# Tail of the gating phase rewritten as explicit per-engine sequences on Pool, ScalarE and VectorE

A Trainium2 kernel in raw Bass, reviewed for correctness before it was run.

## The reference

~~~python
import numpy as np
import jax
import jax.numpy as jnp
def _softmax(x, axis=-1):
    return jax.nn.softmax(x, axis=axis)
def _gelu(x):
    return jax.nn.gelu(x, approximate=True)
def _silu(x):
    return jax.nn.silu(x)
def _sigmoid(x):
    return jax.nn.sigmoid(x)
def _layernorm(x, axis=-1, eps=1e-05):
    m = jnp.mean(x, axis=axis, keepdims=True)
    v = jnp.var(x, axis=axis, keepdims=True)
    return (x - m) / jnp.sqrt(v + eps)
def _scatter_add(tgt, idx, src, axis=0):
    return tgt.at[idx].add(src)
def _segment_sum(src, seg, n):
    return jax.ops.segment_sum(src, seg, n)
kernel_name = 'mk_adj_ffn_d1_adj_r2_445327'
def setup_inputs(seed: int=0):
    np.random.seed(seed)
    _w = jnp.asarray
    def _rec_inputs():
        import jax
        import jax.numpy as jnp
        _gk = jax.random.key(seed)
        x = -0.0002928 + 1 * jax.random.normal(jax.random.fold_in(_gk, 1), (4096, 256), jnp.float32)
        _a = jax.random.bernoulli(jax.random.fold_in(_gk, 2), 0.00390625, (4096, 4096))
        _a = jnp.logical_or(_a, jnp.swapaxes(_a, -1, -2))
        _a = jnp.logical_or(_a, jnp.eye(4096, dtype=bool))
        adj = _a.astype(jnp.int32)
        return (x, adj)
    x, adj = _rec_inputs()
    def _L0_gnn_setup():
        import jax, jax.numpy as jnp
        import numpy as np
        N, D_IN, D_OUT = (4096, 256, 256)
        key = jax.random.key(seed)
        ks = jax.random.split(key, 8)
        scale_in = 1.0 / np.sqrt(D_IN)
        scale_cat = 1.0 / np.sqrt(2 * D_OUT)
        return {'x': jax.random.normal(ks[0], (N, D_IN), dtype=jnp.float32), 'adj': jax.random.randint(ks[1], (N, N), 0, 2, dtype=jnp.int32), 'W_self': jax.random.uniform(ks[2], (D_IN, D_OUT), jnp.float32, -scale_in, scale_in), 'b_self': jax.random.uniform(ks[3], (D_OUT,), jnp.float32, -scale_in, scale_in), 'W_nb': jax.random.uniform(ks[4], (D_IN, D_OUT), jnp.float32, -scale_in, scale_in), 'b_nb': jax.random.uniform(ks[5], (D_OUT,), jnp.float32, -scale_in, scale_in), 'W_comb': jax.random.uniform(ks[6], (2 * D_OUT, D_OUT), jnp.float32, -scale_cat, scale_cat), 'b_comb': jax.random.uniform(ks[7], (D_OUT,), jnp.float32, -scale_cat, scale_cat)}
    _L0_gnn_all = _L0_gnn_setup()
    _L0_gnn_in = {k: v for k, v in _L0_gnn_all.items() if k in ('W_self', 'b_self', 'W_nb', 'b_nb', 'W_comb', 'b_comb')}
    del _L0_gnn_all
    def _L0_ffn_setup():
        import jax, jax.numpy as jnp
        import numpy as np
        B, T, D = (4, 1024, 256)
        E, H, K = (8, 256, 2)
        key = jax.random.key(seed)
        ks = jax.random.split(key, 8)
        s_in = 1.0 / np.sqrt(D)
        s_h = 1.0 / np.sqrt(H)
        return {'x': jax.random.normal(ks[0], (B, T, D), dtype=jnp.float32), 'Wg': jax.random.uniform(ks[1], (D, E), jnp.float32, -s_in, s_in), 'bg': jax.random.uniform(ks[2], (E,), jnp.float32, -s_in, s_in), 'W1': jax.random.uniform(ks[3], (E, D, H), jnp.float32, -s_in, s_in), 'b1': jax.random.uniform(ks[4], (E, H), jnp.float32, -s_in, s_in), 'W2': jax.random.uniform(ks[5], (E, H, H), jnp.float32, -s_h, s_h), 'b2': jax.random.uniform(ks[6], (E, H), jnp.float32, -s_h, s_h)}
    _L0_ffn_all = _L0_ffn_setup()
    _L0_ffn_in = {k: v for k, v in _L0_ffn_all.items() if k in ('Wg', 'bg', 'W1', 'b1', 'W2', 'b2')}
    del _L0_ffn_all
    return {'x': x, 'adj': adj, 'L0_gnn_W_self': _L0_gnn_in['W_self'], 'L0_gnn_b_self': _L0_gnn_in['b_self'], 'L0_gnn_W_nb': _L0_gnn_in['W_nb'], 'L0_gnn_b_nb': _L0_gnn_in['b_nb'], 'L0_gnn_W_comb': _L0_gnn_in['W_comb'], 'L0_gnn_b_comb': _L0_gnn_in['b_comb'], 'L0_ffn_Wg': _L0_ffn_in['Wg'], 'L0_ffn_bg': _L0_ffn_in['bg'], 'L0_ffn_W1': _L0_ffn_in['W1'], 'L0_ffn_b1': _L0_ffn_in['b1'], 'L0_ffn_W2': _L0_ffn_in['W2'], 'L0_ffn_b2': _L0_ffn_in['b2']}
def reference(x, adj, L0_gnn_W_self, L0_gnn_b_self, L0_gnn_W_nb, L0_gnn_b_nb, L0_gnn_W_comb, L0_gnn_b_comb, L0_ffn_Wg, L0_ffn_bg, L0_ffn_W1, L0_ffn_b1, L0_ffn_W2, L0_ffn_b2):
    import jax
    import jax.numpy as jnp
    def _L0_gnn_ref(x, adj, W_self, b_self, W_nb, b_nb, W_comb, b_comb):
        import jax, jax.numpy as jnp
        import numpy as np
        N, D_IN, D_OUT = (4096, 256, 256)
        mask = (adj > 0).astype(x.dtype)
        deg = jnp.sum(mask, axis=1, keepdims=True)
        agg = mask @ x / jnp.maximum(deg, 1.0)
        self_f = x @ W_self + b_self
        nb_f = agg @ W_nb + b_nb
        combined = jnp.concatenate([self_f, nb_f], axis=-1)
        out = combined @ W_comb + b_comb
        return jax.nn.relu(out)
    def _L0_ffn_ref(x, Wg, bg, W1, b1, W2, b2):
        import jax, jax.numpy as jnp
        import numpy as np
        B, T, D = (4, 1024, 256)
        E, H, K = (8, 256, 2)
        Bx, Tx, Dx = x.shape
        xf = x.reshape(-1, Dx)
        logits = xf @ Wg + bg
        topk_scores, topk_idx = jax.lax.top_k(logits, K)
        topk_w = jax.nn.softmax(topk_scores, axis=-1)
        h = jax.nn.gelu(jnp.einsum('nd,edh->neh', xf, W1) + b1, approximate=False)
        y = jnp.einsum('neh,ehf->nef', h, W2) + b2
        sel = jnp.take_along_axis(y, topk_idx[:, :, None], axis=1)
        out = jnp.sum(topk_w[:, :, None] * sel, axis=1)
        return out.reshape(Bx, Tx, -1)
    x = x + _L0_gnn_ref(_layernorm(x, axis=-1), adj, L0_gnn_W_self, L0_gnn_b_self, L0_gnn_W_nb, L0_gnn_b_nb, L0_gnn_W_comb, L0_gnn_b_comb)
    x = x + _L0_ffn_ref(_layernorm(x, axis=-1)[None], L0_ffn_Wg, L0_ffn_bg, L0_ffn_W1, L0_ffn_b1, L0_ffn_W2, L0_ffn_b2)[0]
    return x
_drawn_inputs = setup_inputs
def setup_inputs(seed=0):
    import zlib
    import numpy as np
    out = dict(_drawn_inputs(seed))
    spreads = {}
    factors = {'L0_gnn_b_self': 4.018, 'L0_gnn_b_nb': 3.623, 'L0_ffn_b1': 6.471}
    for name, (base, spread) in spreads.items():
        noise = np.random.default_rng([zlib.crc32(name.encode()), seed]).standard_normal(out[name].shape)
        drawn = base * np.exp(spread * noise) if base else spread * noise
        out[name] = jnp.asarray(drawn.astype(out[name].dtype))
    for name, factor in factors.items():
        out[name] = (out[name] * factor).astype(out[name].dtype)
    return out
~~~

## The kernel before

This version passed the check below.

Parts that the change does not touch are left out, as marked.

~~~python
import math
from contextlib import ExitStack
import concourse.bass as bass
from concourse import mybir
ALU = mybir.AluOpType
ACT = mybir.ActivationFunctionType
AX = mybir.AxisListType
F32 = mybir.dt.float32
F16 = mybir.dt.float16
F8 = mybir.dt.float8e4
BF16 = mybir.dt.bfloat16
I32 = mybir.dt.int32
U32 = mybir.dt.uint32
P = 128
Q = 32
G = P // Q
EPS = 1e-5
XS = 2.0 ** 11
def gnn_moe_kernel(nc, x, adj, W_self, b_self, W_nb, b_nb, W_comb, b_comb, Wg, bg, W1, b1, W2, b2, out):
    N, D = x.shape
    E, _, H = W1.shape
    NT = N // P
    B = 4
    NG = NT // B
    KT = D // P
    NQ = N // G
    TT = 2 * P
    CAP = N + TT
    ET = (2 * N + E * (TT - 1)) // TT
    EA = -(-(N - E * (TT - 1)) // TT)
    EB = ET - EA
    DUM = ET - 2 * N // TT
    ROWS = E * CAP + DUM * TT
    RW = D + 4
    TOK, EXP0, W0, DW = D, D + 1, D + 2, D + 3
    SEG = NG // 2 + 1
    RUNS = SEG * E
# ... lines 38 to 40 left out
    xs_dram = nc.dram_tensor("dispatched", (ROWS, RW), F32, kind="Internal").ap()
    yp_dram = nc.dram_tensor("pair_out", (2 * N, D), F32, kind="Internal").ap()
# ... lines 43 to 47 left out
    with ExitStack() as ctx:
        def sb(name, shape, dt):
            return ctx.enter_context(nc.sbuf_tensor(name, shape, dt))
        def sem(name):
            return ctx.enter_context(nc.semaphore(name))
        bank = [ctx.enter_context(nc.psum_tensor(f"bank{i}", [P, 512], F32)) for i in range(8)]
# ... lines 54 to 134 left out
        NQT = N // TT
# ... lines 136 to 149 left out
        RY, RE, GT = 8, 16, 4
# ... lines 151 to 172 left out
        ZR = 8
# ... lines 174 to 180 left out
        R = 8
# ... lines 182 to 190 left out
        Y = len(yin)
# ... lines 192 to 249 left out
        class Chain:
            def __init__(self, eng, s, base):
                self.eng, self.s, self.base, self.n = eng, s, base, 0
            def __call__(self, ins):
                self.n += 1
                ins.then_inc(self.s, 1)
                self.eng.wait_ge(self.s, self.base + self.n)
        def flat(a, t):
            return a[:, at(t), :].rearrange("p o n -> p (o n)")
        def spread(a, n=B):
            return a[:, :].rearrange("p (o e) -> p o e", o=1).to_broadcast((P, n, E))
        def at(t, n=1):
            return slice(t, t + n) if isinstance(t, int) else bass.ds(t, n)
        def div(t, u, known, lag, n):
            return (known - lag) // n if known is not None else (unroll[0] // n) * kreg[0] + (u - lag) // n
        kreg, unroll = [None], [B]
        X1, NORM, LOGIT, HOT, SLOT = 3, 4, 5, 9, 11
        PT, PL, PR = 2, 3, 8
        EMAX, ESCALE, ESPLIT, PM = 3, 4, 5, 2
        GATE_STEPS = NT + SLOT - B + 1
        def steps(eng, step, peel, end, total=None, tail=0):
            run(eng, step, None, end)
        def run(eng, step, loops, end, n=B, done=0):
            for t in range(done, end):
                step(t, t, t)
        LAST_RANKS, EARLY_PE, EARLY_DVE = NT + PR - B, 1, 1
        TAB1 = EA
        def live(known, lag, total=None):
            total = NT if total is None else total
            return known is None or 0 <= known - lag < total
        def write_pad(eng, e):
            row = eng.value_load(padrow[0:1, e:e + 1], min_val=0, max_val=ROWS - TT)
            eng.dma_start(xs_dram[bass.ds(row, TT), :].rearrange("(p s) n -> p s n", s=2),
                          pad[:, :, :].to_broadcast((P, 2, RW))).then_inc(s_padw, 16)
        WARM = 52
        OWN, PAIRS, AHEAD = 2 * B, NT // 2, 5
        UNIT = 2.0 ** -19
# ... lines 287 to 290 left out
        def pair(ps):
            return ps[:, :].rearrange("p (a d) -> p a d", a=2)
        def x_row(t):
            return rows_f[:, at(t), 0:D].rearrange("p o d -> p (o d)")
        MASKS, HELD = (1, 4, 7, 10, 13), 4
# ... lines 296 to 306 left out
        STATS = {0: 4, 2: 5, 3: 6, 5: 7}
        CONSTS = (1, 4, 7, 10, 13, 16)
# ... lines 309 to 318 left out
        XCUT = (0, 1, 2, 4, 6, NG)
# ... lines 320 to 324 left out
        def write_half(eng, h):
            eng.wait_ge(s_o2, NG + h)
            t = NT - B + h * B // 2
            for g in range(G):
                eng.dma_start(out_v[g, NG - 1, :, h * B // 2 * D:(h + 1) * B // 2 * D],
                              x_sb[Q * g:Q * g + Q, t:t + B // 2, :].rearrange("p e d -> p (e d)")).then_inc(s_out, 16)
        def apart(eng):
            eng.nop(nofuse=True)
        block = ctx.enter_context(nc.Block())
        @block.sync
        def _(sp):
# ... lines 336 to 363 left out
            def load_rows(t):
# ... lines 365 to 382 left out
                if t == R - 1:
                    sp.wait_ge(s_mm, NT)
                    sp.dma_start(b2_bc[:, :, :].rearrange("p e n -> p (e n)"),
                                 b2.rearrange("(o e) n -> o (e n)", o=1).to_broadcast((P, E * H))).then_inc(s_b2, 16)
# ... lines 387 to 398 left out
            def write_out(k):
                sp.wait_ge(s_o2, k + 1)
                for g in range(G):
                    sp.dma_start(out_v[g, k], x_sb[Q * g:Q * g + Q, B * k:B * k + B, :].rearrange("p e d -> p (e d)")).then_inc(s_out, 16)
            for t in range(ET):
                load_rows(t)
# ... lines 405 to 414 left out
        def _(pool):
            gp = nc.gpsimd
            gp.iota(diff[:, :], [[1, P]], base=0, channel_multiplier=-1).then_inc(s_io, 1)
            gp.memset(mhalf[:, :], -0.5).then_inc(s_io, 1)
            for w, b_ in enumerate((b_self, b_nb)):
                pool.dma_start(bcol[:, w, :], b_.rearrange("(t p) -> p t", p=P), allow_slow_non_contiguous=True).then_inc(s_bcol, 16)
            small = dict(channel_multiplier=0, allow_small_or_imprecise_dtypes=True)
            gp.iota(iota8[:, :], [[1, E]], base=0, **small).then_inc(s_io, 1)
            gp.iota(region[:, 0, :], [[CAP, E + 1]], base=0, **small).then_inc(s_io, 1)
            gp.iota(q256[:, :], [[TT, NQT]], base=0, **small).then_inc(s_iot, 1)
            gp.iota(tio[:, :], [[1, EA]], base=0, **small).then_inc(s_iot, 1)
            gp.iota(tileP[:, :], [[0, 1]], base=0, channel_multiplier=TT, allow_small_or_imprecise_dtypes=True).then_inc(s_iot, 1)
            gp.memset(ebase[:, :, :], math.e).then_inc(s_eb, 1)
            gp.iota(row32[:, :, TOK:TOK + 1], [[2 * B * P, NG], [2, B], [0, 1]], base=0, channel_multiplier=2 * B).then_inc(s_io, 1)
            pool.wait_ge(s_io, 5)
            gp.memset(pad[:, :, :], 0.0).then_inc(s_pad, 1)
            pool.wait_ge(s_pad, 1)
            gp.iota(pad32[:, TOK:TOK + 1], [[0, 1]], base=2 * N, channel_multiplier=1).then_inc(s_pad, 1)
            pool.wait_ge(s_pad, 2)
            for g in range(G):
                if g:
                    pool.wait_ge(s_gi, g)
                gp.iota(gidx[Q * g:Q * g + Q, :], [[0, 1]], base=g, channel_multiplier=4 * B).then_inc(s_gi, 1)
            pool.wait_ge(s_gi, G)
            def rstd(k):
                pool.wait_ge(s_ve, k + 1)
                gp.tensor_tensor(rs[:, at(B * k, B)], ve[:, at(B * k, B)], mhalf[:, :], ALU.pow).then_inc(s_rs, 1)
                pool.wait_ge(s_rs, k + 1)
                gp.tensor_tensor(nbx[:, at(B * k, B)], mean[:, at(B * k, B)], rs[:, at(B * k, B)], ALU.mult).then_inc(s_nb, 1)
            def gather(t):
                s = 2 * (t % 2) + 1
                if t >= 2:
                    pool.wait_ge(s_mA, t - 1)
                for b in (2, 3):
                    gp.indirect_dma_start(
                        out=stage[:, s, b - 2, :], out_offset=None, in_=adj_q[:, :],
                        in_offset=bass.IndirectOffsetOnAxis(ap=gidx[:, 0:1], axis=0),
                        element_offset=(b * NQ + t // B * P + t % B) * N).then_inc(s_adj[s], 16)
            def dispatch(t):
                pool.wait_ge(s_lo2, t + 1)
                pool.wait_ge(s_hi2, t + 1)
                pool.wait_ge(s_slot, t // B + 1)
                for c in range(2):
                    gp.indirect_dma_start(
                        out=xs_dram[:, :], out_offset=bass.IndirectOffsetOnAxis(ap=slot[:, t, c:c + 1], axis=0),
                        in_=rows_f[:, t, :], in_offset=None).then_inc(s_sc[t // (NT // 2)], 16)
            def powers_of_e(k):
                if k == 0:
                    pool.wait_ge(s_eb, 1)
                pool.wait_ge(s_gap, k + 1)
                gp.tensor_tensor(egap[:, :, :], ebase[:, :, :], dgap[:, :, :], ALU.pow).then_inc(s_pow, 1)
            def normalise(t):
                gp.tensor_scalar(x_row(t), flat(x_sb, t), rs[:, at(t)], nbx[:, at(t)], ALU.mult, ALU.add).then_inc(s_xhP, 1)
            def self_and_const(k):
                if k == 0:
                    pool.wait_ge(s_cb, 1)
                pool.wait_ge(s_self, 2 * k + 2)
                gp.tensor_tensor(rows_f[:, at(B * k, B), 0:D], rows_f[:, at(B * k, B), 0:D],
                                 const_bc[:, :].rearrange("p (o d) -> p o d", o=1).to_broadcast((P, B, D)), ALU.add).then_inc(s_sfc, 1)
            for k in range(NG):
                rstd(k)
                if k == 1:
                    gather(0)
                if k >= OWN // B:
                    pool.wait_ge(s_nb, k + 1)
                    for t in range(B * k, B * k + B):
                        normalise(t)
                if k in (2, 4, 5, 7):
                    gather((2, 4, 5, 7).index(k) + 1)
            gather(5)
            pool.dma_start(b1c[:, :, :], b1.rearrange("e (t p) -> p e t", p=P), allow_slow_non_contiguous=True).then_inc(s_b12, 16)
            self_and_const(0)
            gather(6)
            self_and_const(1)
            LAST_POWERS = NT + X1
            sent = 0
            for s in range(GATE_STEPS + 1):
                if s > HOT and s % B == (HOT + 1) % B and (s - HOT) // B < NG - 1:
                    powers_of_e((s - HOT) // B)
                if s == LAST_POWERS:
                    powers_of_e(NG - 1)
                if 0 <= s - X1 < NT:
                    t = s - X1
                    pool.wait_ge(s_ve2, t + 1)
                    gp.tensor_tensor(rs[:, t:t + 1], ve[:, t:t + 1], mhalf[:, 0:1], ALU.pow).then_inc(s_rs2, 1)
                    pool.wait_ge(s_rs2, t + 1)
                    gp.tensor_scalar(nb2[:, t:t + 1], mv2[:, t % B, 0:1], rs[:, t:t + 1], -1.0, ALU.mult, ALU.mult).then_inc(s_nb2, 1)
                m = made_in(s)
                if m is not None and m + 2 < NT:
                    gather(m + 2)
                if s in CONSTS:
                    self_and_const(2 + CONSTS.index(s))
                for _ in range(1 if s < NT - B else 2):
                    if sent < B * ((s - SLOT + (s == LAST_POWERS - 1)) // B + 1):
                        dispatch(sent)
                        sent += 1
            def scatter(t):
                a = t % RY
                pool.wait_ge(s_idc, t // GT + 1)
                pool.wait_ge(s_gt, t + 1)
                for s in range(2):
                    gp.indirect_dma_start(
                        out=yp_dram[:, :], out_offset=bass.IndirectOffsetOnAxis(ap=enum[:, t % RE, s:s + 1], axis=0),
                        in_=ysb[:, a, s, :], in_offset=None, bounds_check=2 * N - 1, oob_is_err=False).then_inc(s_ysc[a], 16)
            for t in range(ET):
                scatter(t)
        @block.scalar
        def _(act):
            sc = nc.scalar
            act.dma_start(wraw[:, 2:4].rearrange("p w t n -> p (w t) n"),
                          W_comb.rearrange("(t p) n -> p t n", p=P)).then_inc(s_w, 16)
# ... lines 526 to 537 left out
            def normalise(k):
                act.wait_ge(s_nb, k + 1)
                for t in range(B * k, B * k + B):
                    sc.activation(x_row(t), flat(x_sb, t), ACT.Identity, bias=nbx[:, at(t)], scale=rs[:, at(t)]).then_inc(s_xhA, 1)
            def zt_hi(i):
                act.wait_ge(s_ztp, i + 1)
                if i >= ZR:
                    act.wait_ge(s_sp, i - ZR + 1)
                sc.copy(zT[:, i % ZR, 0].rearrange("p q n -> p (q n)"), zps[i % 3][:, :]).then_inc(s_zth, 1)
            def load_expert(k):
                if k:
# ... lines 549 to 551 left out
            for w in range(2):
                act.wait_ge(s_wtp, w + 1)
                sc.copy(wT[:, w].rearrange("p t n -> p (t n)"), wps[w][:, :]).then_inc(s_wtc, 1)
            normalise(0)
            zt_hi(0)
            zt_hi(1)
            act.wait_ge(s_scw, 2)
            for w in range(KT):
                sc.activation(wf[:, 0, w, :], fold[w][:, :], ACT.Copy, scale=scw[:, 0:1]).then_inc(s_wfh, 1)
            normalise(1)
            for i in range(PAIRS):
                act.wait_ge(s_up, i + 1)
                sc.activation(z_hi[:, at(2 * i, 2), 0:D], pair(ups[i % 2]), ACT.Copy, scale=UNIT).then_inc(s_uh, 1)
                act.wait_ge(s_sp, i + 1)
                sc.activation(rows_f[:, at(2 * i, 2), 0:D], pair(sps[i % 2]), ACT.Copy, scale=scw[:, 2:3]).then_inc(s_self, 1)
                for j in zt_behind(i):
                    zt_hi(j)
                if i in MASKS:
                    t = MASKS.index(i)
                    masks(t, t, t)
            load_expert(0)
            def main_step(t, u, known):
                if live(known, NORM):
                    i = t - NORM
                    act.wait_ge(s_nb2, i + 1)
                    if i >= 2:
                        act.wait_ge(s_lo2, i - 1)
                    apart(act)
                    sc.activation(xh[:, (u - NORM) % 2, :], flat(x_sb, i), ACT.Identity, bias=nb2[:, at(i)], scale=rs[:, at(i)]).then_inc(s_xh2, 1)
                    act.wait_ge(s_xh2, i + 1)
                    apart(act)
                    sc.copy(row16[:, at(i), 0:D].rearrange("p o d -> p (o d)"), xh[:, (u - NORM) % 2, :]).then_inc(s_hi2, 1)
                if live(known, LOGIT):
                    act.wait_ge(s_tp2, t - LOGIT + 1)
                    if known is None or known - LOGIT >= 1:
                        act.wait_ge(s_lgp, t - LOGIT)
                    apart(act)
                    sc.copy(xT[:, :], tp2[:, :]).then_inc(s_xT2, 1)
                if u % B == ESPLIT % B and live(known, ESPLIT):
                    expert_hi(div(t, u, known, ESPLIT, B))
                m = made_in(t)
                if m is not None:
                    masks(m, m, m)
                if t >= ESPLIT and (t - ESPLIT) % B == 0 and (t - ESPLIT) // B < E - 1:
                    load_expert((t - ESPLIT) // B + 1)
            def expert_hi(k):
                act.wait_ge(s_es, k + 1)
                for w in range(2):
                    sc.activation(w12[:, at(k), w, 0].rearrange("p o t n -> p (o t n)"), wst[:, w].rearrange("p t n -> p (t n)"),
                                  ACT.Copy, scale=s12[:, w:w + 1]).then_inc(s_eh, 1)
            steps(act, main_step, 3, NT + LOGIT, tail=1)
            sc.activation(unused[:, :], m100[:, :], ACT.Gelu)
            def gate_rows(j):
                a = j % RY
                act.wait_ge(s_ey, j + 1)
                act.wait_ge(s_idc, j // GT + 1)
                apart(act)
                for s in range(2):
                    last = sc.activation(ysb[:, a, s, :], ysb[:, a, s, :], ACT.Copy, scale=gate[:, j % RE, s:s + 1])
                last.then_inc(s_gt, 1)
            def expert_step(t, u, known):
                if known == TAB1:
                    act.wait_ge(s_tab, 4)
                ex = act.value_load(tab[0:1, 1, at(t)], min_val=0, max_val=E - 1)
                if known is None or known >= 2:
                    act.wait_ge(s_elo, t - 1)
                for h in range(KT):
                    act.wait_ge(s_ehp, 2 * t + h + 1)
                    sc.activation(ehid[:, u % 2, h, :], hps[2 * (u % 2) + h][:, 0:TT], ACT.Gelu,
                                  bias=b1c[:, bass.ds(ex, 1), h], scale=sc1[:, bass.ds(ex, 1)]).then_inc(s_eg, 1)
                act.wait_ge(s_eg, 2 * t + 2)
                if known is None or known >= 2:
                    act.wait_ge(s_eyp, t - 1)
                sc.activation(ehl[:, u % 2, 0].rearrange("p t n -> p (t n)"), ehid[:, u % 2].rearrange("p t n -> p (t n)"),
                              ACT.Copy, scale=shs[:, bass.ds(ex, 1)]).then_inc(s_ehi, 1)
                if t >= GATED:
                    gate_rows(t - GATED)
            GATED = 2
# ... lines 630 to 636 left out
        def _(dve):
            v = nc.vector
            def stats_a(k):
                for e in range(B):
                    v.bn_stats(st6[:, e, :], flat(x_sb, B * k + e)).then_inc(s_st, 1)
                dve.wait_ge(s_st, 2 * B * k + B)
                for e in range(B):
                    if e == 0:
                        apart(dve)
                    v.bn_aggr(mv[:, e, :], st6[:, e, :]).then_inc(s_st, 1)
                dve.wait_ge(s_st, 2 * B * (k + 1))
                v.tensor_scalar(mean[:, at(B * k, B)], mv[:, :, 0], -1.0, None, ALU.mult)
                v.tensor_scalar(ve[:, at(B * k, B)], mv[:, :, 1],
                                EPS, XS ** -2, ALU.add, ALU.mult).then_inc(s_ve, 1)
            def powers(ch, out_, inv, mx):
                ch(v.tensor_scalar(out_.bitcast(U32), mx.bitcast(U32), 0x7F800000, None, ALU.bitwise_and))
# ... lines 653 to 674 left out
            def mask_transpose(t, u, known):
                dve.wait_ge(s_mD, t + 1)
                dve.wait_ge(s_mA, t + 1)
                if known is None or known >= 4:
                    dve.wait_ge(s_mm, t - 3)
                v.transpose(maskT32[u % 4], mask32[u % 2]).then_inc(s_T, 1)
            def zt_lo(i):
                dve.wait_ge(s_zth, i + 1)
                v.tensor_tensor(zT[:, i % ZR, 1].rearrange("p q n -> p (q n)"), zps[i % 3][:, :],
                                zT[:, i % ZR, 0].rearrange("p q n -> p (q n)"), ALU.subtract).then_inc(s_ztl, 1)
            def fold_max(t):
                dve.wait_ge(s_fold, t + 1)
                v.tensor_reduce(fmx[:, 2 * t:2 * t + 1], fold[t][:, :], AX.X, ALU.max, apply_absolute_value=True).then_inc(s_fmx, 1)
            def biases():
                dve.wait_ge(s_bcol, 32)
# ... lines 690 to 695 left out
            dve.wait_ge(s_small, 16)
            v.tensor_reduce(fmx[:, 1:2], wg_f[:, :, :].rearrange("p t n -> p (t n)"), AX.X, ALU.max, apply_absolute_value=True).then_inc(s_fmx, 1)
            stats(1)
            fold_max(1)
# ... lines 700 to 704 left out
            powers(ch, fp2[:, :], fin[:, :], fmr[:, 0:2])
            v.tensor_scalar(scw[:, 0:2], fin[:, :], 2.0 ** 14, None, ALU.mult).then_inc(s_scw, 1)
            v.tensor_scalar(scw[:, 2:4], fp2[:, :], 2.0 ** -14 / XS, None, ALU.mult).then_inc(s_scw, 1)
            v.tensor_scalar(scw[:, 4:5], fin[:, 0:1], 2.0 ** 14 * XS * UNIT, None, ALU.mult).then_inc(s_scw, 1)
            zt_lo(1)
            dve.wait_ge(s_scw, 3)
            for t in range(KT):
                dve.wait_ge(s_wfh, t + 1)
                v.scalar_tensor_tensor(wf[:, 1, t, :], fold[t][:, :], scw[:, 0:1], wf[:, 0, t, :], ALU.mult, ALU.subtract).then_inc(s_wf, 1)
            stats(2)
            v.tensor_scalar(wg_s[:, 0], wg_f[:, :, :], scw[:, 1:2], None, ALU.mult).then_inc(s_wf, 1)
            dve.wait_ge(s_wf, KT + 1)
            v.scalar_tensor_tensor(wg_s[:, 1], wg_f[:, :, :], scw[:, 1:2], wg_s[:, 0], ALU.mult, ALU.subtract).then_inc(s_wf, 1)
            dve.wait_ge(s_idt, 4)
            stats(3)
# ... lines 720 to 723 left out
            for i in range(PAIRS):
                if i in STATS:
                    stats(STATS[i])
                dve.wait_ge(s_uh, i + 1)
                v.scalar_tensor_tensor(z_lo[:, at(2 * i, 2), :], pair(ups[i % 2]), UNIT, z_hi[:, at(2 * i, 2), 0:D],
                                       ALU.mult, ALU.subtract).then_inc(s_ul, 1)
                for j in zt_behind(i):
                    zt_lo(j)
                if i in MASKS:
                    t = MASKS.index(i)
                    if 0 < t <= HELD:
                        mask_transpose(t - 1, t - 1, t - 1)
                    masks(t, t, t)
                if i == 7:
                    const_row()
            def main_step(t, u, known):
                if live(known, NORM):
                    i = t - NORM
                    dve.wait_ge(s_hi2, i + 1)
                    v.tensor_tensor(row16[:, at(i), D:2 * D].rearrange("p o d -> p (o d)"), xh[:, (u - NORM) % 2, :],
                                    row16[:, at(i), 0:D].rearrange("p o d -> p (o d)"), ALU.subtract).then_inc(s_lo2, 1)
                m = turned_in(t)
                if m is not None:
                    mask_transpose(m, m, m)
                if live(known, X1):
                    j, r, p = t - X1, (u - X1) % 4, acc[(u - X1) % 2]
                    dve.wait_ge(s_mm, j + 1)
                    v.tensor_scalar(sdeg[:, r:r + 1], p[:, D:D + 1], 1.0, scw[:, 4:5], ALU.max, ALU.mult).then_inc(s_dg, 1)
                    dve.wait_ge(s_dg, 2 * j + 1)
                    v.reciprocal(rdeg[:, r:r + 1], sdeg[:, r:r + 1]).then_inc(s_dg, 1)
                    dve.wait_ge(s_sfc, j // B + 1)
                    dve.wait_ge(s_dg, 2 * j + 2)
                    v.scalar_tensor_tensor(tsum[:, r % 2, :], p[:, 0:D], rdeg[:, r:r + 1], x_row(j), ALU.mult, ALU.add).then_inc(s_ts, 1)
                    dve.wait_ge(s_ts, j + 1)
                    v.scalar_tensor_tensor(flat(x_sb, j), tsum[:, r % 2, :], 0.0, flat(x_sb, j), ALU.max, ALU.add).then_inc(s_x1, 1)
                if live(known, X1):
                    dve.wait_ge(s_x1, j + 1)
                    apart(dve)
                    v.bn_stats(st6[:, r, :], flat(x_sb, j)).then_inc(s_s2, 1)
                    dve.wait_ge(s_s2, 2 * j + 1)
                    apart(dve)
                    v.bn_aggr(mv2[:, r, :], st6[:, r, :]).then_inc(s_s2, 1)
                    dve.wait_ge(s_s2, 2 * j + 2)
                    v.tensor_scalar(ve[:, at(j)], mv2[:, r, 1:2], EPS, XS ** -2, ALU.add, ALU.mult).then_inc(s_ve2, 1)
                m = made_in(t)
                if m is not None:
                    masks(m, m, m)
                if u % B == EMAX % B and live(known, EMAX):
                    expert_max(div(t, u, known, EMAX, B))
                if u % B == ESCALE % B and live(known, ESCALE):
                    expert_scales(div(t, u, known, ESCALE, B))
                if u % B == ESPLIT % B and live(known, ESPLIT):
                    expert_lo(div(t, u, known, ESPLIT, B))
                if u % B == HOT % B and live(known, HOT):
                    choose(div(t, u, known, HOT, B))
                if t == NT + SLOT - 2 * B - 1:
                    slots(NG - 2)
                elif u % B == SLOT % B and live(known, SLOT) and t != NT + SLOT - 2 * B:
                    slots(div(t, u, known, SLOT, B))
                if known in (NT - 3, NT - 2, NT - 1):
                    table_early(known - NT + 3)
            def expert_max(k):
                dve.wait_ge(s_ew, 32 * (k + 1))
                if k == 0:
                    dve.wait_ge(s_b12, 16)
                    v.tensor_reduce(b1m[:, :], b1c[:, :, :], AX.X, ALU.max, apply_absolute_value=True)
                for w in range(2):
                    last = v.tensor_reduce(emx[:, w:w + 1], wst[:, w].rearrange("p t n -> p (t n)"), AX.X, ALU.max, apply_absolute_value=True)
                last.then_inc(s_emx, 1)
            def expert_scales(k):
                dve.wait_ge(s_emr, k + 1)
                ch = Chain(dve, s_ech, 4 * k)
                ch(v.tensor_scalar(ecl[:, :], emr, 1e-30, None, ALU.max))
# ... lines 797 to 801 left out
                v.tensor_scalar(s12[:, :], ein[:, 0:2], 2.0 ** 14, None, ALU.mult).then_inc(s_es, 1)
            def expert_lo(k):
                dve.wait_ge(s_eh, 2 * k + 2)
                for w in range(2):
                    v.scalar_tensor_tensor(w12[:, at(k), w, 1].rearrange("p o t n -> p (o t n)"),
                                           wst[:, w].rearrange("p t n -> p (t n)"), s12[:, w:w + 1],
                                           w12[:, at(k), w, 0].rearrange("p o t n -> p (o t n)"),
                                           ALU.mult, ALU.subtract).then_inc(s_el, 1)
            def choose(k):
                dve.wait_ge(s_lgp, B * (k + 1))
                v.scalar_tensor_tensor(lg[:, :, :], lbank[k % 2][:, 0:B * E].rearrange("p (b e) -> p b e", b=B), scw[:, 3:4],
                                       spread(bg_bc), ALU.mult, ALU.add).then_inc(s_lg, 1)
# ... lines 814 to 821 left out
                ch(last)
                v.tensor_tensor(dgap[:, :, :], top[:, :, 1:2], top[:, :, 0:1], ALU.subtract).then_inc(s_gap, 1)
                for b_ in range(B):
                    last = v.max_index(tidx[:, b_, :], top[:, b_, :], lg[:, b_, :])
# ... lines 826 to 834 left out
            HN = 5
            def slots(k):
                ch = Chain(dve, s_sl, 5 * k)
                dve.wait_ge(s_pow, k + 1)
# ... lines 839 to 853 left out
            TCH = (0, 6, 9)
# ... lines 855 to 876 left out
            LCH = 10
# ... lines 878 to 891 left out
                ch(v.scalar_tensor_tensor(passed[:, 1, :], cumB, tileP[:, 0:1], coefB, ALU.is_le, ALU.mult))
                ch(v.tensor_reduce(col, passed, AX.X, ALU.add))
                ch(v.scalar_tensor_tensor(col[:, 1:2], col[:, 1:2], tileP[:, 0:1], start[:, 0:1], ALU.add, ALU.add))
                v.tensor_scalar(diag[:, 0, :], ident[:, 0:EB], col[:, 0:1], None, ALU.mult)
                v.tensor_scalar(diag[:, 1, :], ident[:, 0:EB], col[:, 1:2], 1.0 / TT, ALU.mult, ALU.mult).then_inc(s_tdg, 1)
                assert ch.n == LATE_OPS
            LATE_OPS = 11
            def table_late():
                mine = slice(EA, ET)
                dve.wait_ge(s_tps, 1)
                ch = Chain(dve, s_tch, LCH + LATE_OPS)
                ch(v.tensor_copy(runi, tabps[:, 0:EB]))
                ch(v.tensor_scalar(tab[:, 1, mine].bitcast(U32), runi.bitcast(U32), E - 1, None, ALU.bitwise_and))
                v.tensor_copy(texp[:, mine], tab[:, 1, mine])
                v.tensor_scalar(tab[:, 0, mine], tabps[:, EB:2 * EB], float(TT), None, ALU.mult).then_inc(s_tab, 2)
            steps(dve, main_step, 4, NT + HOT - B + 1, tail=1)
            expert_of = {}
            def expert_step(t, u, known):
                if known == TAB1:
                    dve.wait_ge(s_tab, 4)
                if live(known, 0, ET):
                    dve.wait_ge(s_etp, t + 1)
                    if known is None or known >= 2:
                        dve.wait_ge(s_ehp, 2 * t - 2)
                    v.tensor_copy(exT[:, u % 2, :], etp16[u % 2]).then_inc(s_exT, 1)
                if live(known, 3, ET):
                    j, a, ex = t - 3, (t - 3) % RY, expert_of.pop(t - 3)
                    if known == 3:
                        dve.wait_ge(s_b2, 16)
                    dve.wait_ge(s_eyp, j + 1)
                    if j >= RY:
# ... lines 923 to 926 left out
                if live(known, 1, ET):
# ... lines 928 to 930 left out
                    v.scalar_tensor_tensor(ehl[:, r, 1].rearrange("p t n -> p (t n)"), ehid[:, r].rearrange("p t n -> p (t n)"),
                                           shs[:, bass.ds(ex, 1)], ehl[:, r, 0].rearrange("p t n -> p (t n)"),
                                           ALU.mult, ALU.subtract).then_inc(s_elo, 1)
                    if j % GT == 0:
                        gates(j, min(GT, ET - j))
# ... lines 936 to 950 left out
                v.tensor_tensor(enum[:, e:e + n, :], other[:, m % 2, 0:n, :], erow32[:, b:b + n, :, TOK], ALU.add)
                v.tensor_tensor(gate2[:, m % 2, 0:n, :], other[:, m % 2, 0:n, :], erow_f[:, b:b + n, :, DW], ALU.mult).then_inc(s_g2, 1)
                dve.wait_ge(s_g2, 2 * m + 2)
                v.tensor_tensor(gate[:, e:e + n, :], gate2[:, m % 2, 0:n, :], erow_f[:, b:b + n, :, W0], ALU.add).then_inc(s_idc, 1)
            ADDED, ADD_FROM = NG // 2, 32
            def add_first(k):
                dve.wait_ge(s_yl[k % Y], 16 * (k // Y + 1))
                xk = x_sb[:, B * k:B * k + B, :]
                v.tensor_tensor(xk, xk, yin[k % Y][:, :, 0, :], ALU.add).then_inc(s_o1, 1)
            def add_second(k):
                dve.wait_ge(s_o1, k + 1)
                xk = x_sb[:, B * k:B * k + B, :]
                v.tensor_tensor(xk, xk, yin[k % Y][:, :, 1, :], ALU.add).then_inc(s_o2, 1)
            for t in range(EARLY_DVE):
                expert_step(t, t, t)
            for t in range(NT + HOT - B + 1, GATE_STEPS):
                main_step(t, t, t)
            table_columns()
            run(dve, expert_step, None, ET + 3, done=EARLY_DVE)
            for k in range(ADDED, NG - 1):
                add_first(k)
                add_second(k)
            for h in range(2):
                dve.wait_ge(*((s_yl[Y - 1], 16 * (NG // Y)), (s_yh, 16))[h])
                t, es = NT - B + h * B // 2, slice(h * B // 2, (h + 1) * B // 2)
                xh_ = x_sb[:, t:t + B // 2, :]
                v.tensor_tensor(xh_, xh_, yin[Y - 1][:, es, 0, :], ALU.add).then_inc(s_o1, 1)
                dve.wait_ge(s_o1, NG + h)
                v.tensor_tensor(xh_, xh_, yin[Y - 1][:, es, 1, :], ALU.add).then_inc(s_o2, 1)
        @block.tensor
        def _(pe):
            mm = nc.tensor.matmul
            PARTS = ((0, 0), (1, 0), (0, 1))
# ... lines 984 to 1045 left out
            def ranks(t, u, known):
                if u % B == PR % B and live(known, PR):
# ... lines 1048 to 1053 left out
                    mm(tbank, ones[:, :], sel[:, (k + 1) % 2, 0, :], start=True, stop=True).then_inc(s_rkp, 1)
            def main_step(t, u, known):
                if live(known, 0):
                    pe.wait_ge(s_T, t + 1)
                    if known is None or known >= 2:
                        pe.wait_ge(s_ts, t - 1)
                    apart(pe)
                    neighbours(u, 0, known == 0)
                    neighbours(u, 1, known == 0).then_inc(s_mm, 1)
                if u % B == PM and PM <= known < NT + PM:
                    k = div(t, u, known, PM, B)
# ... lines 1065 to 1069 left out
                if live(known, PT):
                    j = t - PT
                    pe.wait_ge(s_lo2, j + 1)
                    if known is None or known - PT >= 1:
                        pe.wait_ge(s_xT2, j)
                    apart(pe)
                    for q in range(2 * KT):
                        last = nc.tensor.transpose(tp2[:, q * P:q * P + P],
                                                   row16[:, at(j), q * P:q * P + P].rearrange("p o d -> p (o d)"), ident[:, :])
                    last.then_inc(s_tp2, 1)
                if live(known, PL):
                    j = t - PL
                    pe.wait_ge(s_xT2, j + 1)
                    k, b = j // B, j % B
                    if b == 0 and k >= 2:
                        pe.wait_ge(s_lg, k - 1)
                    product(lbank[k % 2][:, b * E:b * E + E], lambda q: xT[:, q * P:q * P + P], lambda wp, kt: wg_s[:, wp, kt, :],
                            True, True).then_inc(s_lgp, 1)
                if t < NT:
                    ranks(t, u, known)
# ... lines 1090 to 1161 left out
_INS = ['x', 'adj', 'L0_gnn_W_self', 'L0_gnn_b_self', 'L0_gnn_W_nb', 'L0_gnn_b_nb', 'L0_gnn_W_comb', 'L0_gnn_b_comb',
        'L0_ffn_Wg', 'L0_ffn_bg', 'L0_ffn_W1', 'L0_ffn_b1', 'L0_ffn_W2', 'L0_ffn_b2']
def kernel(**inputs):
# ... lines 1165 to 1170 left out
    for name in _INS:
        a = _np.ascontiguousarray(inputs[name])
        arrays[f"in_{name}_dram"] = a
        args.append(nc.dram_tensor(f"in_{name}_dram", a.shape, _mybir.dt.from_np(a.dtype), kind="ExternalInput").ap())
    args.append(nc.dram_tensor("out_0_dram", inputs['x'].shape, _mybir.dt.float32, kind="ExternalOutput").ap())
# ... lines 1176 to 1179 left out
~~~

## The change

The last rows of the gating pipeline used to run as extra trips of the generic step functions, with special cases for the last groups. The change factors the step bodies into named helpers (`low`, `quotient`, `normalise_again`, `transposed`, `powers_of_row`). It runs the generic loops only to `NT` and then writes each engine's drain out by hand. The aim is a shorter critical path into the last two `choose`/`slots` groups: off-path work such as `expert_lo(E - 1)` moves later, and steps that would stall move behind ones that are ready. In the loop, dispatch now goes one row tile per step, where from step `NT - B` on it used to send up to two.

~~~diff
--- before.py
+++ after.py
@@ -265,9 +265,8 @@
         kreg, unroll = [None], [B]
         X1, NORM, LOGIT, HOT, SLOT = 3, 4, 5, 9, 11
         PT, PL, PR = 2, 3, 8
         EMAX, ESCALE, ESPLIT, PM = 3, 4, 5, 2
-        GATE_STEPS = NT + SLOT - B + 1
         def steps(eng, step, peel, end, total=None, tail=0):
             run(eng, step, None, end)
         def run(eng, step, loops, end, n=B, done=0):
             for t in range(done, end):
@@ -485,30 +484,37 @@
             pool.dma_start(b1c[:, :, :], b1.rearrange("e (t p) -> p e t", p=P), allow_slow_non_contiguous=True).then_inc(s_b12, 16)
             self_and_const(0)
             gather(6)
             self_and_const(1)
-            LAST_POWERS = NT + X1
-            sent = 0
-            for s in range(GATE_STEPS + 1):
-                if s > HOT and s % B == (HOT + 1) % B and (s - HOT) // B < NG - 1:
+            def powers_of_row(t):
+                pool.wait_ge(s_ve2, t + 1)
+                gp.tensor_tensor(rs[:, t:t + 1], ve[:, t:t + 1], mhalf[:, 0:1], ALU.pow).then_inc(s_rs2, 1)
+                pool.wait_ge(s_rs2, t + 1)
+                gp.tensor_scalar(nb2[:, t:t + 1], mv2[:, t % B, 0:1], rs[:, t:t + 1], -1.0, ALU.mult, ALU.mult).then_inc(s_nb2, 1)
+            for s in range(NT):
+                if s > HOT and s % B == (HOT + 1) % B:
                     powers_of_e((s - HOT) // B)
-                if s == LAST_POWERS:
-                    powers_of_e(NG - 1)
-                if 0 <= s - X1 < NT:
-                    t = s - X1
-                    pool.wait_ge(s_ve2, t + 1)
-                    gp.tensor_tensor(rs[:, t:t + 1], ve[:, t:t + 1], mhalf[:, 0:1], ALU.pow).then_inc(s_rs2, 1)
-                    pool.wait_ge(s_rs2, t + 1)
-                    gp.tensor_scalar(nb2[:, t:t + 1], mv2[:, t % B, 0:1], rs[:, t:t + 1], -1.0, ALU.mult, ALU.mult).then_inc(s_nb2, 1)
+                if s >= X1:
+                    powers_of_row(s - X1)
                 m = made_in(s)
                 if m is not None and m + 2 < NT:
                     gather(m + 2)
                 if s in CONSTS:
                     self_and_const(2 + CONSTS.index(s))
-                for _ in range(1 if s < NT - B else 2):
-                    if sent < B * ((s - SLOT + (s == LAST_POWERS - 1)) // B + 1):
-                        dispatch(sent)
-                        sent += 1
+                if s >= SLOT:
+                    dispatch(s - SLOT)
+            sent = NT - SLOT
+            for t in (NT - 3, NT - 2):
+                powers_of_row(t)
+                if t == NT - 2:
+                    powers_of_e(NG - 2)
+                dispatch(sent)
+                sent += 1
+            powers_of_row(NT - 1)
+            dispatch(sent)
+            powers_of_e(NG - 1)
+            for t in range(sent + 1, NT):
+                dispatch(t)
             def scatter(t):
                 a = t % RY
                 pool.wait_ge(s_idc, t // GT + 1)
                 pool.wait_ge(s_gt, t + 1)
@@ -569,25 +575,28 @@
                 if i in MASKS:
                     t = MASKS.index(i)
                     masks(t, t, t)
             load_expert(0)
+            def normalise_again(i):
+                act.wait_ge(s_nb2, i + 1)
+                if i >= 2:
+                    act.wait_ge(s_lo2, i - 1)
+                apart(act)
+                sc.activation(xh[:, i % 2, :], flat(x_sb, i), ACT.Identity, bias=nb2[:, at(i)], scale=rs[:, at(i)]).then_inc(s_xh2, 1)
+                act.wait_ge(s_xh2, i + 1)
+                apart(act)
+                sc.copy(row16[:, at(i), 0:D].rearrange("p o d -> p (o d)"), xh[:, i % 2, :]).then_inc(s_hi2, 1)
+            def transposed(j):
+                act.wait_ge(s_tp2, j + 1)
+                if j:
+                    act.wait_ge(s_lgp, j)
+                apart(act)
+                sc.copy(xT[:, :], tp2[:, :]).then_inc(s_xT2, 1)
             def main_step(t, u, known):
                 if live(known, NORM):
-                    i = t - NORM
-                    act.wait_ge(s_nb2, i + 1)
-                    if i >= 2:
-                        act.wait_ge(s_lo2, i - 1)
-                    apart(act)
-                    sc.activation(xh[:, (u - NORM) % 2, :], flat(x_sb, i), ACT.Identity, bias=nb2[:, at(i)], scale=rs[:, at(i)]).then_inc(s_xh2, 1)
-                    act.wait_ge(s_xh2, i + 1)
-                    apart(act)
-                    sc.copy(row16[:, at(i), 0:D].rearrange("p o d -> p (o d)"), xh[:, (u - NORM) % 2, :]).then_inc(s_hi2, 1)
+                    normalise_again(t - NORM)
                 if live(known, LOGIT):
-                    act.wait_ge(s_tp2, t - LOGIT + 1)
-                    if known is None or known - LOGIT >= 1:
-                        act.wait_ge(s_lgp, t - LOGIT)
-                    apart(act)
-                    sc.copy(xT[:, :], tp2[:, :]).then_inc(s_xT2, 1)
+                    transposed(t - LOGIT)
                 if u % B == ESPLIT % B and live(known, ESPLIT):
                     expert_hi(div(t, u, known, ESPLIT, B))
                 m = made_in(t)
                 if m is not None:
@@ -598,9 +607,19 @@
                 act.wait_ge(s_es, k + 1)
                 for w in range(2):
                     sc.activation(w12[:, at(k), w, 0].rearrange("p o t n -> p (o t n)"), wst[:, w].rearrange("p t n -> p (t n)"),
                                   ACT.Copy, scale=s12[:, w:w + 1]).then_inc(s_eh, 1)
-            steps(act, main_step, 3, NT + LOGIT, tail=1)
+            steps(act, main_step, 3, NT)
+            normalise_again(NT - 4)
+            transposed(NT - 5)
+            normalise_again(NT - 3)
+            transposed(NT - 4)
+            expert_hi(E - 1)
+            normalise_again(NT - 2)
+            transposed(NT - 3)
+            transposed(NT - 2)
+            normalise_again(NT - 1)
+            transposed(NT - 1)
             sc.activation(unused[:, :], m100[:, :], ACT.Gelu)
             def gate_rows(j):
                 a = j % RY
                 act.wait_ge(s_ey, j + 1)
@@ -735,37 +754,39 @@
                         mask_transpose(t - 1, t - 1, t - 1)
                     masks(t, t, t)
                 if i == 7:
                     const_row()
+            def low(i):
+                dve.wait_ge(s_hi2, i + 1)
+                v.tensor_tensor(row16[:, at(i), D:2 * D].rearrange("p o d -> p (o d)"), xh[:, i % 2, :],
+                                row16[:, at(i), 0:D].rearrange("p o d -> p (o d)"), ALU.subtract).then_inc(s_lo2, 1)
+            def quotient(j):
+                r, p = j % 4, acc[j % 2]
+                dve.wait_ge(s_mm, j + 1)
+                v.tensor_scalar(sdeg[:, r:r + 1], p[:, D:D + 1], 1.0, scw[:, 4:5], ALU.max, ALU.mult).then_inc(s_dg, 1)
+                dve.wait_ge(s_dg, 2 * j + 1)
+                v.reciprocal(rdeg[:, r:r + 1], sdeg[:, r:r + 1]).then_inc(s_dg, 1)
+                dve.wait_ge(s_sfc, j // B + 1)
+                dve.wait_ge(s_dg, 2 * j + 2)
+                v.scalar_tensor_tensor(tsum[:, r % 2, :], p[:, 0:D], rdeg[:, r:r + 1], x_row(j), ALU.mult, ALU.add).then_inc(s_ts, 1)
+                dve.wait_ge(s_ts, j + 1)
+                v.scalar_tensor_tensor(flat(x_sb, j), tsum[:, r % 2, :], 0.0, flat(x_sb, j), ALU.max, ALU.add).then_inc(s_x1, 1)
+                dve.wait_ge(s_x1, j + 1)
+                apart(dve)
+                v.bn_stats(st6[:, r, :], flat(x_sb, j)).then_inc(s_s2, 1)
+                dve.wait_ge(s_s2, 2 * j + 1)
+                apart(dve)
+                v.bn_aggr(mv2[:, r, :], st6[:, r, :]).then_inc(s_s2, 1)
+                dve.wait_ge(s_s2, 2 * j + 2)
+                v.tensor_scalar(ve[:, at(j)], mv2[:, r, 1:2], EPS, XS ** -2, ALU.add, ALU.mult).then_inc(s_ve2, 1)
             def main_step(t, u, known):
                 if live(known, NORM):
-                    i = t - NORM
-                    dve.wait_ge(s_hi2, i + 1)
-                    v.tensor_tensor(row16[:, at(i), D:2 * D].rearrange("p o d -> p (o d)"), xh[:, (u - NORM) % 2, :],
-                                    row16[:, at(i), 0:D].rearrange("p o d -> p (o d)"), ALU.subtract).then_inc(s_lo2, 1)
+                    low(t - NORM)
                 m = turned_in(t)
                 if m is not None:
                     mask_transpose(m, m, m)
                 if live(known, X1):
-                    j, r, p = t - X1, (u - X1) % 4, acc[(u - X1) % 2]
-                    dve.wait_ge(s_mm, j + 1)
-                    v.tensor_scalar(sdeg[:, r:r + 1], p[:, D:D + 1], 1.0, scw[:, 4:5], ALU.max, ALU.mult).then_inc(s_dg, 1)
-                    dve.wait_ge(s_dg, 2 * j + 1)
-                    v.reciprocal(rdeg[:, r:r + 1], sdeg[:, r:r + 1]).then_inc(s_dg, 1)
-                    dve.wait_ge(s_sfc, j // B + 1)
-                    dve.wait_ge(s_dg, 2 * j + 2)
-                    v.scalar_tensor_tensor(tsum[:, r % 2, :], p[:, 0:D], rdeg[:, r:r + 1], x_row(j), ALU.mult, ALU.add).then_inc(s_ts, 1)
-                    dve.wait_ge(s_ts, j + 1)
-                    v.scalar_tensor_tensor(flat(x_sb, j), tsum[:, r % 2, :], 0.0, flat(x_sb, j), ALU.max, ALU.add).then_inc(s_x1, 1)
-                if live(known, X1):
-                    dve.wait_ge(s_x1, j + 1)
-                    apart(dve)
-                    v.bn_stats(st6[:, r, :], flat(x_sb, j)).then_inc(s_s2, 1)
-                    dve.wait_ge(s_s2, 2 * j + 1)
-                    apart(dve)
-                    v.bn_aggr(mv2[:, r, :], st6[:, r, :]).then_inc(s_s2, 1)
-                    dve.wait_ge(s_s2, 2 * j + 2)
-                    v.tensor_scalar(ve[:, at(j)], mv2[:, r, 1:2], EPS, XS ** -2, ALU.add, ALU.mult).then_inc(s_ve2, 1)
+                    quotient(t - X1)
                 m = made_in(t)
                 if m is not None:
                     masks(m, m, m)
                 if u % B == EMAX % B and live(known, EMAX):
@@ -775,11 +796,9 @@
                 if u % B == ESPLIT % B and live(known, ESPLIT):
                     expert_lo(div(t, u, known, ESPLIT, B))
                 if u % B == HOT % B and live(known, HOT):
                     choose(div(t, u, known, HOT, B))
-                if t == NT + SLOT - 2 * B - 1:
-                    slots(NG - 2)
-                elif u % B == SLOT % B and live(known, SLOT) and t != NT + SLOT - 2 * B:
+                if u % B == SLOT % B and live(known, SLOT):
                     slots(div(t, u, known, SLOT, B))
                 if known in (NT - 3, NT - 2, NT - 1):
                     table_early(known - NT + 3)
             def expert_max(k):
@@ -903,9 +922,21 @@
                 ch(v.tensor_copy(runi, tabps[:, 0:EB]))
                 ch(v.tensor_scalar(tab[:, 1, mine].bitcast(U32), runi.bitcast(U32), E - 1, None, ALU.bitwise_and))
                 v.tensor_copy(texp[:, mine], tab[:, 1, mine])
                 v.tensor_scalar(tab[:, 0, mine], tabps[:, EB:2 * EB], float(TT), None, ALU.mult).then_inc(s_tab, 2)
-            steps(dve, main_step, 4, NT + HOT - B + 1, tail=1)
+            steps(dve, main_step, 4, NT)
+            low(NT - 4)
+            quotient(NT - 3)
+            expert_scales(E - 1)
+            quotient(NT - 2)
+            low(NT - 3)
+            choose(NG - 2)
+            low(NT - 2)
+            quotient(NT - 1)
+            slots(NG - 2)
+            low(NT - 1)
+            expert_lo(E - 1)
+            choose(NG - 1)
             expert_of = {}
             def expert_step(t, u, known):
                 if known == TAB1:
                     dve.wait_ge(s_tab, 4)
@@ -962,10 +993,9 @@
                 xk = x_sb[:, B * k:B * k + B, :]
                 v.tensor_tensor(xk, xk, yin[k % Y][:, :, 1, :], ALU.add).then_inc(s_o2, 1)
             for t in range(EARLY_DVE):
                 expert_step(t, t, t)
-            for t in range(NT + HOT - B + 1, GATE_STEPS):
-                main_step(t, t, t)
+            slots(NG - 1)
             table_columns()
             run(dve, expert_step, None, ET + 3, done=EARLY_DVE)
             for k in range(ADDED, NG - 1):
                 add_first(k)
~~~

## The check

The check is the build for the chip, then a run in the instruction-level simulator with its race detector on. The run must end, and the outputs must be finite and agree with the reference within bounds. The ways it can end:

A. it passes
B. a data race: two accesses to the same memory (SBUF, PSUM or DRAM) that nothing orders, a PSUM bank conflict among them
C. a semaphore race: a wait that different increments can meet, or an increment or clear that is not ordered with a wait and can change what the wait sees
D. deadlock or hang: instructions wait on each other for ever, whether the build finds the cycle, the simulator stops, or the run times out
E. NaN or inf turns up in an output or on the way
F. wrong values: finite, but they differ from the reference by more than the check allows
G. a read of memory that was never written or still holds another tile's data, or an access out of bounds
H. the build refuses the kernel: no space, an operand or instruction that the hardware rules do not allow, or a check of the builder such as low-precision accumulation
I. the chip stops the program with an error

## The review, before the run

With NT=32, B=4, NG=8 and E=8, the old tail trips can be enumerated and compared with the new lists.

**VectorE, completeness.**
- Old trips 32 to 39 ran: low28, quotient29, expert_scales7, low29, quotient30, expert_lo7, choose6, low30, quotient31, slots6, low31, choose7, expert_step(0), slots7.
- The new list holds the same items. Only two things move: quotient30 goes before low29, and expert_lo7 goes after low31.
- `table_early` fires at 29 to 31 and `slots(5)` at 31, so both stay inside the loop.

**ScalarE.** The items are the same. Only `transposed(30)` moves ahead of `normalise_again(31)`. The last `load_expert` is at t=29, inside the loop.

**Pool.**
- powers_of_row covers 0..28 in the loop, then 29, 30, 31.
- powers_of_e covers 0..5 in the loop (s=10..30), then 6 and 7.
- dispatch covers 0..20 in the loop, then 21, 22, 23, then 24..31. Every index appears once and in order, so the counts on `s_sc` are unchanged.

**Deadlock, the main risk.**
- quotient30 needs neighbours(30), which needs quotient28 through `s_ts`. It does not need low29.
- low29 needs norm29, which needs powers_of_row(29), which needs quotient29. All come earlier.
- choose6 needs `s_lgp` 28, that is PL(27), which needs transposed(27). PE passes PT(28) first, and low28 is done.
- powers_of_e(6) needs choose6. Pool has by then issued rows 29 and 30, so low29 is not starved. slots6 waits `s_pow` 7, and Pool supplies that before it asks for row 31.
- low30 needs norm30, which sits behind expert_hi7 on ScalarE. That needs expert_scales7, which comes earlier on VectorE.
- transposed(30) needs PT(30) (low30, transposed(29)) and PL(29). None of these needs norm31.
- choose7 needs PL(31), which traces back to powers_of_row(31). dispatch(22) comes before that and needs only slots5.
- powers_of_e(7) before dispatch(24) is safe, because choose7 needs no dispatch.
- slots6 still precedes low31, as before, so the unchanged PE rank order still fits.

**Buffer reuse.**
- `mv2[:, r]` has four slots. quotient30 overwrites row 26's slot, and low28 already implies Pool finished nb2 for row 28. Its st6, tsum and sdeg slots were consumed by earlier rows under the `s_s2`, `s_x1` and `s_dg` waits.
- `xh` has two slots, guarded by `act.wait_ge(s_lo2, i - 1)`. `i % 2` equals the old `(u - NORM) % 2`.
- `dgap` and `egap` are single buffers. The order slots5, choose6, slots6, choose7 is kept, so each powers_of_e read or write is enclosed by `s_gap` and `s_pow`.
- `xT` and `tp2` keep their `s_lgp`, `s_xT2` and `s_tp2` handshakes.
- `lbank[1]` for group 7 is guarded by `pe.wait_ge(s_lg, k - 1)`.

**PSUM.** choose6 is no longer ordered behind transposed(28), since expert_lo7 no longer stands between them. It reads `lbank[0]` while ScalarE may read `tp2`. The old loop already allowed choose5 against transposed(25), so those banks must differ. quotient against `tp2` reads was likewise already concurrent.

**Semaphore order.** `s_lo2`, `s_hi2`, `s_xT2`, `s_dg`, `s_s2` and `s_ve2` each have one producer that still runs its rows in ascending order.

**Numerics.** The helper formulas are copied unchanged.

**Least trust.** The later expert_lo7 is safe if the unshown PE code does not need `s_el` 16 before PL(31), and if nothing reuses `wst` early. It still precedes choose7 and the early expert_step on VectorE, so this looks sound. Two smaller doubts are whether `made_in` and `turned_in` can be non-None from step 32 on, and whether unshown code uses `GATE_STEPS`. Five masks are ready before the loop and one per step is needed, so the masks should end before 32.

Chances: A 88%, B 4%, C 1%, D 4%, E 0.3%, F 1%, G 0.7%, H 0.8%, I 0.2%.

Forecast: A.

## The result

The version passed the check. It also gave the right result on a Trainium2 chip.

## Which parts matter

Each of these was run through the same check:

- the change without its part at lines 573 to 602 (from `def main_step(t, u, known):`) of the kernel before: passed the check
- the change without its part at lines 749 to 781 (from `j, r, p = t - X1, (u - X1) % 4, acc[(u - X1) % 2]`) of the kernel before: passed the check

## Why

The change reorders waits on three in-order engines, so the real question is whether the new lists can wait on each other in a circle. Here `NT` = 32, `B` = 4, `NG` = 8 and `E` = 8.

**Same work, few moves.** The old VectorE trips 32 to 37 expand to low28, quotient29, expert_scales7, low29, quotient30, expert_lo7, choose6, low30, quotient31, slots6, low31, choose7. Slots7 came at trip 39.
- On VectorE, quotient30 moves before low29 and expert_lo7 moves after low31.
- On ScalarE, only `transposed(NT - 2)` moves, ahead of `normalise_again(NT - 1)`.
- On Pool, the order of power steps stays row 29, row 30, e6, row 31, e7. Only the dispatches between them shift.

**Pool against VectorE.** `powers_of_e(NG - 2)` waits for choose6, which stands before low30 and quotient31. Choose6 needs 28 logit products, so it needs transposed27 but nothing from row 31. Slots6 waits for `s_pow` 7, and Pool gives that before it waits for quotient31.

Two slips here would hang:
- `powers_of_e(NG - 1)` before `powers_of_row(NT - 1)` would wait for choose7. Choose7 needs low31, then row 31's normalisation, then the row power standing behind that wait.
- Dispatch 24 before `powers_of_e(NG - 2)` would wait for slots6, which waits for that power. Of the hand-written dispatches only 21 stands before that power, and `s_slot` must be 6 for it, which slots5 supplies in trip 31.

**ScalarE against VectorE.** `expert_hi(E - 1)` stands before `normalise_again(NT - 2)` and waits for `s_es` 8. On VectorE `expert_scales(E - 1)` stands before low30, so the wait is met. Placed after low30, it would close a circle.

Transposed30 needs low30 and product 29, and neither needs row 31's normalisation. Moving transposed31 ahead of that normalisation would hang, because low31 must come first.

**Buffers.**
- `xh` has two slots. `act.wait_ge(s_lo2, i - 1)` makes row 31's write wait for low29, the reader that moved later. Transposed29, which stands earlier on ScalarE, gives the same order, because TensorE's transpose of row 29 waits for `s_lo2` 30.
- Quotient30 overwrites row 26's slot of `mv2`. Low28 comes first and implies `s_nb2` has reached 29, above the 27 needed.
- `dgap` and `egap` have one copy each. Choose7 still follows slots6, which has waited for the earlier power.
- `neighbours` for row 31 waits for `s_ts` 30, so `acc` is free.
- `wst` for the last expert is safe from reload, because the last `load_expert` is in ScalarE trip 29.

**PSUM.** Choose6 no longer waits behind expert_lo7, so its read of `lbank[0]` may overlap transposed28's read of `tp2`. The passing kernel before already allowed that pair: choose4 in trip 25 also reads `lbank[0]` and was not ordered against transposed21.

**The two partial runs.** Without the ScalarE part the old ScalarE order runs with the new Pool and VectorE lists, and it passes. So the moved transpose is not needed for correctness, and the other lists do not rely on it.

Without the part at lines 749 to 781, the loop keeps the inline quotient and the old slots special case. That case fires only at trips 34 and 35, which the shorter loop never reaches. Together with the full run, it supports that `quotient` is a faithful copy of the inline steps.

**Not settled.** No run removes the Pool rewrite or the VectorE tail alone. The slips above are not run. TensorE's table, expert and late rank steps are only partly printed, so their waits on `s_el` and the early expert step are covered by the passing run, not by reading.

## On a chip

The version also gave the right result on a Trainium2 chip, but the number of chip runs is not stated, so rare interleavings of the less constrained order stay open. The Trainium skill's PSUM page says that two engines on one bank and quadrant at once collide, reads against reads included. The bank placement of `lbank` and `tp2` is in lines left out, and that they do not share a bank rests on the passing runs.

## The review in hindsight

The forecast was right. What decided it was expanding both versions into numbered lists and following each moved step to its suppliers, for example "That needs expert_scales7, which comes earlier on VectorE" and "Pool supplies that before it asks for row 31." Those lines rule out circles that a reordering of this kind could make.

One argument has a small real flaw. For the bank question the review cites choose5 against transposed(25), but `lbank[k % 2]` makes choose5 read `lbank[1]`, while choose6 reads `lbank[0]`. The matching precedent is choose4 in trip 25 against transposed21, which was equally unordered, so the conclusion stands.

The doubt about a late expert_lo7 was a fair place to put the least trust, since TensorE's wait for it is not printed. The passing run closes it.

## What to carry to other kernels

When the tail of a software pipeline is unrolled by hand across in-order engines, expand the old and new trips into numbered lists, confirm that every item occurs once, and list only the moved items. For each moved wait, and for each wait that a moved step now stands behind, follow the supplier back, through what stands earlier on the supplier's engine, and check that no step on the way stands behind that wait. Then look for orderings that the old sequence gave by accident, PSUM bank sharing among them, and compare with a steady-state trip that uses the same buffer parity.
